# A change to a kernel

A Trainium2 kernel in Tile for eight cores. Each change is traced through the code before it is run; then its result is given, and at the end why.

## The reference

~~~python
import numpy as np
import jax
import jax.numpy as jnp
def _softmax(x, axis=-1):
    return jax.nn.softmax(x, axis=axis)
def _gelu(x):
    return jax.nn.gelu(x, approximate=True)
def _silu(x):
    return jax.nn.silu(x)
def _sigmoid(x):
    return jax.nn.sigmoid(x)
def _layernorm(x, axis=-1, eps=1e-05):
    m = jnp.mean(x, axis=axis, keepdims=True)
    v = jnp.var(x, axis=axis, keepdims=True)
    return (x - m) / jnp.sqrt(v + eps)
def _scatter_add(tgt, idx, src, axis=0):
    return tgt.at[idx].add(src)
def _segment_sum(src, seg, n):
    return jax.ops.segment_sum(src, seg, n)
kernel_name = 'mk_macaron_d1_jaxref_r4_a2a419'
def setup_float32(seed: int=0):
    np.random.seed(seed)
    _w = jnp.asarray
    def _L0_attn_setup():
        import jax, jax.numpy as jnp
        import numpy as np
        D_MODEL = 256
        N_HEADS = 16
        HEAD_DIM = D_MODEL // N_HEADS
        ROPE_THETA = 10000.0
        def _rope_cache(seq_len, head_dim, dtype, theta=ROPE_THETA):
            half = head_dim // 2
            inv_freq = 1.0 / theta ** (jnp.arange(half, dtype=jnp.float32) / half)
            t = jnp.arange(seq_len, dtype=jnp.float32)
            freqs = jnp.outer(t, inv_freq)
            emb = jnp.concatenate([freqs, freqs], axis=-1)
            return (jnp.cos(emb).astype(dtype), jnp.sin(emb).astype(dtype))
        def _rotate_half(x):
            d = x.shape[-1]
            x1, x2 = (x[..., :d // 2], x[..., d // 2:])
            return jnp.concatenate([-x2, x1], axis=-1)
        def _apply_rope(x, cos, sin):
            return x * cos + _rotate_half(x) * sin
        key = jax.random.key(0)
        ks = jax.random.split(key, 9)
        B, L, D = (2, 512, D_MODEL)
        s = 1.0 / np.sqrt(D)
        return {'x': jax.random.normal(ks[0], (B, L, D), dtype=jnp.float32), 'Wq': jax.random.normal(ks[1], (D, D), dtype=jnp.float32) * s, 'bq': jnp.zeros((D,), dtype=jnp.float32), 'Wk': jax.random.normal(ks[2], (D, D), dtype=jnp.float32) * s, 'bk': jnp.zeros((D,), dtype=jnp.float32), 'Wv': jax.random.normal(ks[3], (D, D), dtype=jnp.float32) * s, 'bv': jnp.zeros((D,), dtype=jnp.float32), 'Wo': jax.random.normal(ks[4], (D, D), dtype=jnp.float32) * s, 'bo': jnp.zeros((D,), dtype=jnp.float32)}
    _L0_attn_in = _L0_attn_setup()
    def _L0_ffn_setup():
        import jax, jax.numpy as jnp
        import numpy as np
        NUM_EXPERTS = 8
        TOP_K = 2
        key = jax.random.key(0)
        ks = jax.random.split(key, 4)
        B, S, H, F = (4, 1024, 256, 1024)
        x = jax.random.normal(ks[0], (B, S, H), dtype=jnp.float32)
        router_w = jax.random.normal(ks[1], (H, NUM_EXPERTS), dtype=jnp.float32) * 0.02
        w1 = jax.random.normal(ks[2], (H, F), dtype=jnp.float32) * 0.02
        b1 = jnp.zeros((F,), dtype=jnp.float32)
        w2 = jax.random.normal(ks[3], (F, H), dtype=jnp.float32) * 0.02
        b2 = jnp.zeros((H,), dtype=jnp.float32)
        return {'x': x, 'router_w': router_w, 'w1': w1, 'b1': b1, 'w2': w2, 'b2': b2}
    _L0_ffn_in = _L0_ffn_setup()
    _d = {'L0_attn_x': _L0_attn_in['x'], 'L0_attn_Wq': _L0_attn_in['Wq'], 'L0_attn_bq': _L0_attn_in['bq'], 'L0_attn_Wk': _L0_attn_in['Wk'], 'L0_attn_bk': _L0_attn_in['bk'], 'L0_attn_Wv': _L0_attn_in['Wv'], 'L0_attn_bv': _L0_attn_in['bv'], 'L0_attn_Wo': _L0_attn_in['Wo'], 'L0_attn_bo': _L0_attn_in['bo'], 'L0_ffn_router_w': _L0_ffn_in['router_w'], 'L0_ffn_w1': _L0_ffn_in['w1'], 'L0_ffn_b1': _L0_ffn_in['b1'], 'L0_ffn_w2': _L0_ffn_in['w2'], 'L0_ffn_b2': _L0_ffn_in['b2']}
    _x0 = _d['L0_attn_x']
    _d['L0_attn_x'] = jax.random.normal(jax.random.fold_in(jax.random.key(0), 1), (4, 2048, 256), dtype=_x0.dtype)
    del _x0
    return _d
def reference_float32(L0_attn_x, L0_attn_Wq, L0_attn_bq, L0_attn_Wk, L0_attn_bk, L0_attn_Wv, L0_attn_bv, L0_attn_Wo, L0_attn_bo, L0_ffn_router_w, L0_ffn_w1, L0_ffn_b1, L0_ffn_w2, L0_ffn_b2):
    def _L0_attn_ref(x, Wq, bq, Wk, bk, Wv, bv, Wo, bo):
        import jax, jax.numpy as jnp
        import numpy as np
        D_MODEL = 256
        N_HEADS = 16
        HEAD_DIM = D_MODEL // N_HEADS
        ROPE_THETA = 10000.0
        def _rope_cache(seq_len, head_dim, dtype, theta=ROPE_THETA):
            half = head_dim // 2
            inv_freq = 1.0 / theta ** (jnp.arange(half, dtype=jnp.float32) / half)
            t = jnp.arange(seq_len, dtype=jnp.float32)
            freqs = jnp.outer(t, inv_freq)
            emb = jnp.concatenate([freqs, freqs], axis=-1)
            return (jnp.cos(emb).astype(dtype), jnp.sin(emb).astype(dtype))
        def _rotate_half(x):
            d = x.shape[-1]
            x1, x2 = (x[..., :d // 2], x[..., d // 2:])
            return jnp.concatenate([-x2, x1], axis=-1)
        def _apply_rope(x, cos, sin):
            return x * cos + _rotate_half(x) * sin
        B, L, D = x.shape
        H, Hd = (N_HEADS, HEAD_DIM)
        scale = Hd ** (-0.5)
        def proj(W, b):
            return (x @ W.T + b).reshape(B, L, H, Hd).transpose(0, 2, 1, 3)
        q = proj(Wq, bq)
        k = proj(Wk, bk)
        v = proj(Wv, bv)
        cos, sin = _rope_cache(L, Hd, x.dtype)
        q = _apply_rope(q, cos, sin)
        k = _apply_rope(k, cos, sin)
        scores = jnp.einsum('bhqd,bhkd->bhqk', q, k) * scale
        attn = jax.nn.softmax(scores, axis=-1)
        ctx = jnp.einsum('bhqk,bhkd->bhqd', attn, v)
        ctx = ctx.transpose(0, 2, 1, 3).reshape(B, L, D)
        return ctx @ Wo.T + bo
    def _L0_ffn_ref(x, router_w, w1, b1, w2, b2):
        import jax, jax.numpy as jnp
        import numpy as np
        NUM_EXPERTS = 8
        TOP_K = 2
        B, S, H = x.shape
        xt = x.reshape(-1, H)
        router_logits = jnp.matmul(xt, router_w)
        router_probs = jax.nn.softmax(router_logits, axis=-1)
        top_k_probs, top_k_indices = jax.lax.top_k(router_probs, TOP_K)
        top_k_probs = top_k_probs / jnp.sum(top_k_probs, axis=-1, keepdims=True)
        one_hot = jax.nn.one_hot(top_k_indices, NUM_EXPERTS, dtype=xt.dtype)
        combine = jnp.einsum('tk,tke->te', top_k_probs, one_hot)
        expert_out = jnp.matmul(jax.nn.gelu(jnp.matmul(xt, w1) + b1), w2) + b2
        out = expert_out * jnp.sum(combine, axis=-1, keepdims=True)
        return out.reshape(B, S, H)
    x = L0_attn_x
    x = x + 0.5 * _L0_ffn_ref(_layernorm(x, axis=-1), L0_ffn_router_w, L0_ffn_w1, L0_ffn_b1, L0_ffn_w2, L0_ffn_b2)
    x = x + _L0_attn_ref(_layernorm(x, axis=-1), L0_attn_Wq, L0_attn_bq, L0_attn_Wk, L0_attn_bk, L0_attn_Wv, L0_attn_bv, L0_attn_Wo, L0_attn_bo)
    x = x + 0.5 * _L0_ffn_ref(_layernorm(x, axis=-1), L0_ffn_router_w, L0_ffn_w1, L0_ffn_b1, L0_ffn_w2, L0_ffn_b2)
    return x
_drawn_inputs = setup_float32
def setup_float32(seed=0):
    import zlib
    import numpy as np
    out = dict(_drawn_inputs(seed))
    spreads = {'L0_attn_bq': (0.0, 0.8),
     'L0_attn_bk': (0.0, 0.8),
     'L0_attn_bv': (0.0, 0.1),
     'L0_attn_bo': (0.0, 0.1),
     'L0_ffn_b1': (0.0, 0.1),
     'L0_ffn_b2': (0.0, 0.1)}
    factors = {'L0_ffn_router_w': 8.0}
    for name, (base, spread) in spreads.items():
        noise = np.random.default_rng([zlib.crc32(name.encode()), seed]).standard_normal(out[name].shape)
        drawn = base * np.exp(spread * noise) if base else spread * noise
        out[name] = jnp.asarray(drawn.astype(out[name].dtype))
    for name, factor in factors.items():
        out[name] = (out[name] * factor).astype(out[name].dtype)
    return out
def setup_inputs():
    return {k: jnp.asarray(v).astype(jnp.bfloat16) for k, v in setup_float32(0).items()}
def reference(**inputs):
    out = reference_float32(**{k: v.astype(jnp.float32) for k, v in inputs.items()})
    return jax.tree.map(lambda v: v.astype(jnp.bfloat16), out)
~~~

## The kernel

This version passes the check below. Parts that the changes do not touch are left out, as marked.

~~~python
import numpy as np
import ml_dtypes
import concourse.bass as bass
import concourse.tile as tile
from concourse import mybir
from concourse.libnrt import PhysicalAddress, logical_to_physical_core_id
from concourse.kernels.custom_comms.operand import get_peer_info
ACT = mybir.ActivationFunctionType
ALU = mybir.AluOpType
AX = mybir.AxisListType
F32 = mybir.dt.float32
BF = mybir.dt.bfloat16
ET = mybir.EngineType
P = 128
D = 256
NH = 16
NT = 8
CT = 4
CW = CT * P
NF = 8
SCALE = 0.25
EPS = 1e-5
GC0 = 0.7978845608028654
GC1 = 0.044715
HOLD = 1.001
def input_shard_spec():
    return {"L0_attn_x": (("core_a", "core_b"), "hbm", None)}
def _constants():
# ... lines 29 to 38 left out
    ident = np.eye(P, dtype=np.float32).astype(ml_dtypes.bfloat16)
# ... lines 40 to 57 left out
def kernel(tc, ins, outs):
# ... lines 59 to 63 left out
    x_in = ins["L0_attn_x"][0].rearrange("(p n) d -> p n d", n=NT)
    out_view = outs[0].rearrange("b (h p n) d -> (b h) p n d", h=2, n=NT)
    import contextlib
    with contextlib.ExitStack() as es:
        cp = es.enter_context(tc.sbuf_pool(name="const", bufs=1))
        wp = es.enter_context(tc.sbuf_pool(name="work", bufs=2))
        ptp = es.enter_context(tc.sbuf_pool(name="pt", bufs=6))
        ps_s = es.enter_context(tc.psum_pool(name="ps_s", bufs=3))
        ps_a = es.enter_context(tc.psum_pool(name="ps_a", bufs=1))
        ps_m = es.enter_context(tc.psum_pool(name="ps_m", bufs=1))
        def ctile(shape, dt, name):
            return cp.tile(shape, dt, name=name, tag=name)
        def pmisc(shape, dt, name):
            return ps_m.tile(shape, dt, name=name, tag="misc")
        def pacc(shape, dt, name):
            return ps_a.tile(shape, dt, name=name, tag="acc")
        def pbig(shape, dt, name):
            return ps_s.tile(shape, dt, name=name, tag="s")
        xp = [ctile([P, CT, D], BF, f"x{c}") for c in range(2)]
        wraw = {k: ctile([P, 2, D], BF, f"raw{k}") for k in ("Wk", "Wq", "Wv", "Wo")}
        mats = ctile([P, 2 * P + 68], BF, "mats")
        ident, fold, sel = mats[:, 0:P], mats[:, P : 2 * P], mats[:, 2 * P :]
# ... lines 86 to 91 stand in the diff
        def wview(k):
            return ins[k].rearrange("(c p) f -> p c f", p=P)
        nc.sync.dma_start(out=xp[0][:, 0:2, :], in_=x_in[:, 0:2, :])
        nc.scalar.dma_start(out=xp[0][:, 2:4, :], in_=x_in[:, 2:4, :])
        nc.sync.dma_start(out=mats[:], in_=d_mats[:, :])
        nc.scalar.dma_start(out=wraw["Wk"][:], in_=wview("L0_attn_Wk"))
        nc.sync.dma_start(out=wraw["Wq"][:], in_=wview("L0_attn_Wq"))
        nc.scalar.dma_start(out=w1[:], in_=wview("L0_ffn_w1"))
        nc.sync.dma_start(out=b1r[:], in_=ins["L0_ffn_b1"][:].rearrange("(t p) -> t p", p=P))
        nc.sync.dma_start(out=rw[:], in_=wview("L0_ffn_router_w"))
        nc.sync.dma_start(out=xp[1][:], in_=x_in[:, CT:, :])
        nc.sync.dma_start(out=w2[:], in_=wview("L0_ffn_w2"))
# ... lines 104 to 109 stand in the diff
        nc.vector.memset(warm[:], 0.0)
        ones = ctile([1, CW], BF, "ones")
        nc.vector.memset(ones[:], 1.0)
        nhalf = ctile([P, CT], F32, "nhalf")
        nc.gpsimd.memset(nhalf[:], -0.5)
        va = [ctile([P, CT, NH, 32], BF, f"va{c}") for c in range(4)]
        kT = [ctile([P, 4, CW], BF, f"kT{c}") for c in range(4)]
        qT = [ctile([P, 4, CW], BF, f"qT{c}") for c in range(2)]
        b1 = ctile([P, NF], F32, "b1")
        wT = {}
        bqk = {k: ctile([P, 4], F32, f"P{k}") for k in ("bq", "bk")}
        bvb = ctile([P, D], F32, "bvb")
        x1 = [ctile([P, CT, D], F32, f"x1_{c}") for c in range(2)]
# ... lines 123 to 162 stand in the diff
                    nc.tensor.matmul(lp[:, t, :], lhsT=xnT[:, c, t * P : (t + 1) * P], rhs=rw[:, c, :],
                                     start=(c == 0), stop=(c == 1))
            m = wp.tile([P, CT, 1], F32, name=f"rm{tag}", tag="rm")
            l = wp.tile([P, CT, 8], F32, name=f"rl{tag}", tag="rl")
            nc.vector.tensor_reduce(m[:, :n], lp[:, :n], axis=AX.X, op=ALU.max)
            nc.vector.tensor_tensor(l[:, :n], lp[:, :n], m[:, :n].to_broadcast([P, n, 8]), op=ALU.subtract)
            return l
        def router_exp(l, n, tag):
            e = wp.tile([P, CT, 8], F32, name=f"re{tag}", tag="re")
            nc.scalar.activation(e[:, :n], l[:, :n], ACT.Exp)
            return e
        def router_w(e, n, tag):
            z = wp.tile([P, CT, 1], F32, name=f"rz{tag}", tag="rz")
            top = wp.tile([P, CT, 8], F32, name=f"rt{tag}", tag="rt")
            w = wp.tile([P, CT, 1], F32, name=f"rw{tag}", tag="rwt", bufs=4)
            nc.vector.tensor_reduce(z[:, :n], e[:, :n], axis=AX.X, op=ALU.add)
            nc.vector.reciprocal(z[:, :n], z[:, :n])
            nc.vector.tensor_tensor(e[:, :n], e[:, :n], z[:, :n].to_broadcast([P, n, 8]), op=ALU.mult)
            for t in range(n):
                nc.vector.max(top[:, t, :], e[:, t, :])
            nc.vector.tensor_tensor(z[:, :n], top[:, :n, 0:1], top[:, :n, 1:2], op=ALU.add)
            nc.vector.reciprocal(z[:, :n], z[:, :n])
            nc.vector.tensor_tensor(top[:, :n, 0:2], top[:, :n, 0:2], z[:, :n].to_broadcast([P, n, 2]), op=ALU.mult)
            nc.vector.scalar_tensor_tensor(w[:, :n], top[:, :n, 0:1], 0.0, top[:, :n, 1:2], op0=ALU.add, op1=ALU.add)
# ... lines 187 to 255 stand in the diff
            for i in range(2):
                for o in range(2):
                    nc.tensor.transpose(ps[:, i, o * P : (o + 1) * P], wraw[k][:, o, i * P : (i + 1) * P], ident)
            if k in ("Wk", "Wq"):
                t = ctile([P, 2, NH, 32], BF, f"T{k}")
                v = ps[:].rearrange("p c (h d) -> p c h d", d=16)
                nc.scalar.copy(t[:, :, :, 0:16], v)
                nc.scalar.activation(t[:, :, :, 16:24], v[:, :, :, 8:16], ACT.Copy, scale=-1.0)
                nc.scalar.copy(t[:, :, :, 24:32], v[:, :, :, 0:8])
            else:
                t = ctile([P, 2, D], BF, f"T{k}")
                nc.vector.tensor_copy(t[:], ps[:])
            wT[k] = t
        def prep_bias_rows():
            for i, k in ((1, "bq"), (2, "bk")):
                t = ctile([1, NH, 32], BF, f"T{k}")
                v = rows[0:1, i, :].rearrange("p (h d) -> p h d", d=16)
                nc.gpsimd.tensor_copy(t[:, :, 0:16], v)
                nc.gpsimd.tensor_scalar(t[:, :, 16:24], v[:, :, 8:16], -1.0, None, op0=ALU.mult)
                nc.gpsimd.tensor_copy(t[:, :, 24:32], v[:, :, 0:8])
                wT[k] = t
        def prep_bias():
            ps = pacc([P, 8 + D], F32, "bps")
            for i, k in ((0, "bq"), (1, "bk")):
                for g in range(4):
                    nc.tensor.matmul(ps[:, 4 * i + g : 4 * i + g + 1], lhsT=wT[k][0:1, 4 * g : 4 * g + 4, :],
                                     rhs=ones[0:1, 0:1], start=True, stop=True)
            nc.tensor.matmul(ps[:, 8:], lhsT=ones[0:1, :P], rhs=rows[0:1, 3, :], start=True, stop=True)
            def evacuate():
                nc.vector.tensor_copy(bqk["bq"][:], ps[:, 0:4])
# ... lines 286 to 321 stand in the diff
                                         start=(i == 0), stop=(i == 1))
# ... lines 323 to 329 stand in the diff
                (recv,) = cc.sems
                for arm in tc.SwitchCoreId([ET.Pool], n=128):
                    peer_pid, rid, mask = _route(arm, (arm.logical % 8) ^ 1)
                    cc.remote_dma(kT[2 + c][:], kT[c][:], remote_sem=recv, pid=peer_pid, routing_id=rid, dma_engine_mask=mask)
                    cc.remote_dma(va[2 + c][:], va[c][:], remote_sem=recv, pid=peer_pid, routing_id=rid, dma_engine_mask=mask)
# ... lines 335 to 340 stand in the diff
                for arm in tc.SwitchCoreId([ET.Pool, ET.SP], n=128):
                    rank = arm.logical % 8
                    if rank == 0:
                        total = 0
                        for r in range(1, 8):
                            src = PhysicalAddress.from_phys(
                                logical_to_physical_core_id(arm.logical + r, arm.pa.node_id), node_id=arm.pa.node_id)
# ... lines 348 to 356 stand in the diff
                                      dma_engine_mask=mask)
        def mk_batches():
            out = []
            def seg(name, q0, n, kts, partial):
                m = 512 // n
                for g in range(4):
                    for i in range(0, len(kts), m):
                        out.append(dict(seg=name, q0=q0, n=n, g=g, kts=kts[i : i + m], first=i == 0,
                                        last=i + m >= len(kts), partial=partial))
# ... lines 366 to 371 left out
            for k, b in enumerate(out):
# ... lines 373 to 393 left out
        def emit_pv(b):
            n, g = b["n"], b["g"]
            if b["first"]:
                acc_now[0] = ps_a.tile([P, CW], F32, name=f"acc{b['id']}", tag="acc")
            acc = acc_now[0]
            for m, kt in enumerate(b["kts"]):
                kc, kk = divmod(kt, CT)
                for j in range(4):
                    nc.tensor.matmul(acc[32 * j : 32 * j + 32, :n], lhsT=va[kc][:, kk, 4 * g + j, :],
                                     rhs=b["p"][j // 2][:, j % 2, m * n : (m + 1) * n],
                                     start=(b["first"] and m == 0), stop=(b["last"] and m == len(b["kts"]) - 1),
                                     tile_position=(0, 32 * j))
            if not b["last"]:
                return None
            with tc.high_priority():
# ... lines 409 to 411 left out
                if b["partial"] == 1:
                    nc.vector.tensor_tensor(part[g][:], acc[:], part[g][:], op=ALU.add)
                    return None
                fin = wp.tile([P, CW], BF, name=f"fin{b['id']}", tag="fin", bufs=4)
                if b["partial"] == 2:
                    nc.vector.tensor_tensor(fin[:], acc[:], part[g][:], op=ALU.add)
                else:
                    nc.vector.tensor_copy(fin[:, :n], acc[:, :n])
                return fin
        ctx_of = {}
        def norm_gen(fin, t0, n, g, name):
            if g == 0:
                ctx_of[t0] = wp.tile([P, n, D], BF, name=f"ctx{name}", tag=f"ctx{n}", bufs=1)
            ctx = ctx_of[t0]
            yield 99
            ps = pmisc([P, n, 68], F32, f"nz{name}{g}")
            for t in range(n):
                nc.tensor.matmul(ps[:, t, :], lhsT=fin[:, t * P : (t + 1) * P], rhs=sel, start=True, stop=True)
            rec = recs[:, g, t0 : t0 + n, :]
            nc.vector.reciprocal(rec, ps[:, :, 64:68])
            nc.vector.tensor_tensor(
                ctx[:, :, g * 64 : (g + 1) * 64].rearrange("p t (j d) -> p t j d", d=16),
# ... lines 434 to 476 stand in the diff
                yield from ffn2_mm(ps[:], hT, t)
                nc.vector.scalar_tensor_tensor(y[:, t, :], ps[:], w[:, t, :], x2[:, t0 + t, :],
                                               op0=ALU.mult, op1=ALU.add)
                yield 99
# ... lines 481 to 501 stand in the diff
            exchange(1)
            for g in range(4):
# ... lines 504 to 564 stand in the diff
                yield from k_group(0, 1, an, pmisc)
                yield from q_group(0, 1, an, pmisc)
                yield from k_group(0, 2, an, pmisc)
                yield from k_group(0, 3, an, pmisc)
                exchange(0)
                yield from q_group(0, 2, an, pmisc)
# ... lines 571 to 586 stand in the diff
                        queue.pop(0)
            def pump_norm():
                if norms and safe[0] and next(norms[0], None) is None:
# ... lines 590 to 592 left out
            for k, b in enumerate(batches):
                if k > 0:
# ... lines 595 to 612 stand in the diff
                if not safe[0]:
                    pump(1)
            while queue:
                pump(1000)
~~~

## The check

Each version is built for the chip and then run in the instruction-level simulator with its race detector on. The run must end, and the outputs must be finite and agree with the reference within bounds. A version can fail by a data race, a semaphore race, a deadlock, NaN or inf, wrong values, a read of memory that it has not written, or a refusal by the build. The simulator fills memory that was never written with NaN and refuses most reads of bytes that still belong to an earlier tile. Tile gives a tile its slot at its first write; tiles of one tag take their slots in the order in which the code first writes them, while other ready work may be reordered; a deadlock over slots is found when the kernel is built.

## Change 1, to the kernel above

~~~diff
--- before.py
+++ after.py
@@ -86,6 +86,7 @@
         w1 = ctile([P, 2, 1024], BF, "w1")
         w2 = ctile([P, NF, D], BF, "w2")
         b1r = ctile([NF, P], BF, "b1r")
+        b1row = ctile([1, NF, P], BF, "b1row")
         rw = ctile([P, 2, 8], BF, "rw")
         rope = ctile([P, 1024], F32, "rope")
         rows = ctile([1, 5, D], BF, "rows")
@@ -104,6 +105,7 @@
         nc.sync.dma_start(out=wraw["Wv"][:], in_=wview("L0_attn_Wv"))
         nc.sync.dma_start(out=wraw["Wo"][:], in_=wview("L0_attn_Wo"))
         nc.sync.dma_start(out=rope[:], in_=d_table[bass.ds(pid * P, P), :])
+        nc.sync.dma_start(out=b1row[:].rearrange("p t d -> p (t d)"), in_=ins["L0_ffn_b1"][:].unsqueeze(0))
         for i, k in enumerate(["L0_ffn_b2", "L0_attn_bq", "L0_attn_bk", "L0_attn_bv", "L0_attn_bo"]):
             nc.gpsimd.dma_start(out=rows[0:1, i, :], in_=ins[k][:].unsqueeze(0))
         warm = ctile([P, CW], BF, "warm")
@@ -123,40 +125,54 @@
         x2 = ctile([P, NT, D], F32, "x2")
         part = [ctile([P, CW], F32, f"part{g}") for g in range(4)]
         recs = ctile([P, 4, NT, 4], F32, "recs")
-        def ln_stats(src, n, tag, before=None):
+        def ln_pair_stats(src, a, b, mv, st, tag):
+            r = wp.tile([P, 2], F32, name=f"rs{tag}{a}", tag="rs", bufs=6)
+            for t in range(a, b):
+                nc.vector.bn_stats(st[:, t, :], src[:, t, :])
+            for t in range(a, b):
+                nc.vector.bn_aggr(mv[:, t, :], st[:, t, :])
+            nc.gpsimd.tensor_scalar(r[:, : b - a], mv[:, a:b, 1], EPS, None, op0=ALU.add)
+            nc.gpsimd.tensor_tensor(r[:, : b - a], r[:, : b - a], nhalf[:, : b - a], op=ALU.pow)
+            return r
+        def ln_pair_norm(src, dst, a, b, mv, r, eng):
+            for t in range(a, b):
+                eng.tensor_scalar(dst[:, t, :], src[:, t, :], mv[:, t, 0:1], r[:, t - a : t - a + 1],
+                                  op0=ALU.subtract, op1=ALU.mult)
+        def ln_gen(src, dst, n, tag, before=None, pool_first=False):
             st = wp.tile([P, CT, 6], F32, name=f"st{tag}", tag="st")
             mv = wp.tile([P, CT, 2], F32, name=f"mv{tag}", tag="mv")
-            rs = {}
+            rs = []
             for a in range(0, n, 2):
                 b = min(a + 2, n)
-                r = wp.tile([P, 2], F32, name=f"rs{tag}{a}", tag="rs", bufs=6)
-                for t in range(a, b):
-                    if before is not None:
+                if before is not None:
+                    for t in range(a, b):
                         before(t)
-                for t in range(a, b):
-                    nc.vector.bn_stats(st[:, t, :], src[:, t, :])
-                for t in range(a, b):
-                    nc.vector.bn_aggr(mv[:, t, :], st[:, t, :])
-                nc.gpsimd.tensor_scalar(r[:, : b - a], mv[:, a:b, 1], EPS, None, op0=ALU.add)
-                nc.gpsimd.tensor_tensor(r[:, : b - a], r[:, : b - a], nhalf[:, : b - a], op=ALU.pow)
-                for t in range(a, b):
-                    rs[t] = r[:, t - a : t - a + 1]
-            return mv, rs
-        def ln_norm(src, dst, n, stats):
-            mv, rs = stats
-            for t in range(n):
-                nc.vector.tensor_scalar(dst[:, t, :], src[:, t, :], mv[:, t, 0:1], rs[t], op0=ALU.subtract, op1=ALU.mult)
-        def layernorm(src, dst, n, tag):
-            ln_norm(src, dst, n, ln_stats(src, n, tag))
-        def transposed(src, n, tag, pool=None, copy=None):
+                rs.append(ln_pair_stats(src, a, b, mv, st, tag))
+                if a == 0 and pool_first:
+                    ln_pair_norm(src, dst, a, b, mv, rs[0], nc.gpsimd)
+                yield 99
+            for i, a in enumerate(range(0, n, 2)):
+                if not (a == 0 and pool_first):
+                    ln_pair_norm(src, dst, a, min(a + 2, n), mv, rs[i], nc.vector)
+                    yield 99
+        def layernorm(*args, **kw):
+            run(ln_gen(*args, **kw))
+        def transpose_gen(src, n, tag, out, pool=None, copy=None):
             w = n * P
             dst = wp.tile([P, 2, w], BF, name=f"tT{tag}", tag=f"tT{n}")
             ps = (pool or pmisc)([P, 2, w], BF, f"tp{tag}")
             for t in range(n):
+                if t == 2:
+                    yield HOLD
                 for c in range(2):
                     nc.tensor.transpose(ps[:, c, t * P : (t + 1) * P], src[:, t, c * P : (c + 1) * P], ident)
             (copy or nc.vector.tensor_copy)(dst[:], ps[:])
-            return dst
+            out.append(dst)
+            yield 99
+        def transposed(*args, **kw):
+            out = []
+            run(transpose_gen(*args, out, **kw))
+            return out[0]
         def router_mm(xnT, n, tag, lp):
             for t in range(n):
                 for c in range(2):
@@ -187,69 +203,77 @@
             nc.vector.tensor_scalar(w[:, :n], w[:, :n], 0.5, None, op0=ALU.mult)
             return w
         def ffn2_mm(ps, hT, t):
+            nc.tensor.matmul(ps, lhsT=ones[:, :P], rhs=rows[0:1, 0, :], start=True, stop=False)
             for f in range(NF):
-                nc.tensor.matmul(ps, lhsT=hT[:, f, t * P : (t + 1) * P], rhs=w2[:, f, :], start=(f == 0), stop=False)
-                if f % 2 == 1:
+                nc.tensor.matmul(ps, lhsT=hT[:, f, t * P : (t + 1) * P], rhs=w2[:, f, :], start=False, stop=(f == NF - 1))
+                if f % 2 == 1 and f < NF - 1:
                     yield HOLD
-            nc.tensor.matmul(ps, lhsT=ones[:, :P], rhs=rows[0:1, 0, :], start=False, stop=True)
         def run(gen):
             for _ in gen:
                 pass
-        def hidden_direct(xnT, n, tag):
+        def hidden_direct(xnT, tag, after):
+            hT = wp.tile([P, NF, CW], BF, name=f"hT{tag}", tag="hT4", bufs=2)
+            for f0 in range(0, NF, 2):
+                ps = pbig([P, 2, CW], F32, f"hp{tag}{f0}")
+                for a in range(2):
+                    for c in range(2):
+                        nc.tensor.matmul(ps[:, a, :], lhsT=w1[:, c, (f0 + a) * P : (f0 + a + 1) * P], rhs=xnT[:, c, :],
+                                         start=(c == 0), stop=(c == 1))
+                for a in range(2):
+                    nc.scalar.activation(hT[:, f0 + a, :], ps[:, a, :], ACT.Gelu_apprx_tanh, bias=b1[:, f0 + a : f0 + a + 1])
+                after(f0, hT)
+            return hT
+        def hidden_last(make_xnT, tag):
+            hT = wp.tile([P, NF, P], BF, name=f"hT{tag}", tag="hT1", bufs=1)
+            ps = pbig([P, 2, 4, P], F32, f"hp{tag}")
+            for f in range(NF):
+                nc.tensor.matmul(ps[:, f // 4, f % 4, :], lhsT=b1row[0:1, f, :], rhs=ones[0:1, :P], start=True, stop=False)
+            xnT = make_xnT()
+            for f in range(NF):
+                for c in range(2):
+                    nc.tensor.matmul(ps[:, f // 4, f % 4, :], lhsT=w1[:, c, f * P : (f + 1) * P], rhs=xnT[:, c, :],
+                                     start=False, stop=(c == 1))
+            def gelu():
+                for a in range(2):
+                    nc.scalar.activation(hT[:, 4 * a : 4 * a + 4, :], ps[:, a], ACT.Gelu_apprx_tanh)
+            return hT, xnT, gelu
+        def hidden_tanh(xnT, n, tag, out):
             w = n * P
             hT = wp.tile([P, NF, w], BF, name=f"hT{tag}", tag=f"hT{n}", bufs=2 if n == 4 else 1)
             k = 512 // w
-            for f0 in range(0, NF, 2 * k):
-                ps = pbig([P, 2, k, w], F32, f"hp{tag}{f0}")
+            s = 2 * k
+            npair = NF // s
+            for p in range(npair + 1):
+                cur = hT[:, p * s : (p + 1) * s, :] if p < npair else None
+                old = hT[:, (p - 1) * s : p * s, :] if p > 0 else None
                 for a in range(2):
-                    for b in range(k):
-                        f = f0 + a * k + b
-                        for c in range(2):
-                            nc.tensor.matmul(ps[:, a, b, :], lhsT=w1[:, c, f * P : (f + 1) * P], rhs=xnT[:, c, :],
+                    if cur is not None:
+                        f0 = p * s + a * k
+                        ps = pmisc([P, k, w], F32, f"hp{tag}{f0}")
+                        mms = [(b, c) for b in range(k) for c in range(2)]
+                        for i, (b, c) in enumerate(mms):
+                            if i == len(mms) // 2:
+                                yield HOLD
+                            nc.tensor.matmul(ps[:, b, :], lhsT=w1[:, c, (f0 + b) * P : (f0 + b + 1) * P], rhs=xnT[:, c, :],
                                              start=(c == 0), stop=(c == 1))
-                for a in range(2):
-                    for b in range(k):
-                        f = f0 + a * k + b
-                        nc.scalar.activation(hT[:, f, :], ps[:, a, b, :], ACT.Gelu_apprx_tanh, bias=b1[:, f : f + 1])
-            return hT
-        def hidden_tanh(xnT, n, tag, out):
-            w = n * P
-            hT = wp.tile([P, NF, w], BF, name=f"hT{tag}", tag=f"hT{n}", bufs=2 if n == 4 else 1)
-            u = hT
-            k = 512 // w
-            s = 2 * k
-            th = {}
-            def tanh_part(f0):
-                v = wp.tile([P, s, w], BF, name=f"gv{tag}{f0}", tag="gv")
-                uu = u[:, f0 : f0 + s, :]
-                nc.vector.tensor_tensor(v[:], uu, uu, op=ALU.mult)
-                nc.vector.tensor_scalar(v[:], v[:], GC1, 1.0, op0=ALU.mult, op1=ALU.add)
-                nc.vector.tensor_tensor(v[:], v[:], uu, op=ALU.mult)
-                th[f0] = v
-            def finish_part(f0):
-                t = wp.tile([P, s, w], BF, name=f"gt{tag}{f0}", tag="gt")
-                nc.scalar.activation(t[:], th[f0][:], ACT.Tanh, scale=GC0)
-                nc.vector.tensor_scalar(t[:], t[:], 1.0, 0.5, op0=ALU.add, op1=ALU.mult)
-                nc.vector.tensor_tensor(hT[:, f0 : f0 + s, :], t[:], u[:, f0 : f0 + s, :], op=ALU.mult)
-            pend = None
-            for f0 in range(0, NF, k):
-                ps = pmisc([P, k, w], F32, f"hp{tag}{f0}")
-                for b in range(k):
-                    f = f0 + b
-                    for c in range(2):
-                        nc.tensor.matmul(ps[:, b, :], lhsT=w1[:, c, f * P : (f + 1) * P], rhs=xnT[:, c, :],
-                                         start=(c == 0), stop=(c == 1))
-                nc.vector.tensor_tensor(u[:, f0 : f0 + k, :], ps[:],
-                                        b1[:, f0 : f0 + k].unsqueeze(2).to_broadcast([P, k, w]), op=ALU.add)
-                if f0 % s == s - k:
-                    if pend is not None:
-                        finish_part(pend)
-                    pend = f0 + k - s
-                    tanh_part(pend)
-                yield 199
-            yield 199
-            finish_part(pend)
-            yield 99
+                        nc.vector.tensor_tensor(hT[:, f0 : f0 + k, :], ps[:],
+                                                b1[:, f0 : f0 + k].unsqueeze(2).to_broadcast([P, k, w]), op=ALU.add)
+                    else:
+                        yield 99
+                    if old is not None and a == 0:
+                        nc.vector.tensor_scalar(v[:], v[:], GC1, 1.0, op0=ALU.mult, op1=ALU.add)
+                        nc.vector.tensor_tensor(v[:], v[:], old, op=ALU.mult)
+                    if old is not None and a == 1:
+                        th = wp.tile([P, s, w], BF, name=f"gt{tag}{p}", tag="gt")
+                        nc.scalar.activation(th[:], v[:], ACT.Tanh, scale=GC0)
+                    if cur is not None and a == 1:
+                        v = wp.tile([P, s, w], BF, name=f"gv{tag}{p}", tag="gv")
+                        nc.gpsimd.tensor_tensor(v[:], cur, cur, op=ALU.mult)
+                    yield 99
+                if old is not None:
+                    nc.vector.tensor_scalar(th[:], th[:], 1.0, 0.5, op0=ALU.add, op1=ALU.mult)
+                    nc.vector.tensor_tensor(old, th[:], old, op=ALU.mult)
+                yield 99
             out.append(hT)
         def prep_weight(k, pool, eng):
             ps = pool([P, 2, D], BF, f"wps{k}")
@@ -286,36 +310,42 @@
                 nc.vector.tensor_copy(bqk["bk"][:], ps[:, 4:8])
                 nc.vector.tensor_copy(bvb[:], ps[:, 8:])
             return evacuate
+        def proj_mm(w, g, xnT, ps):
+            for i in range(2):
+                nc.tensor.matmul(ps[:], lhsT=wT[w][:, i, 4 * g : 4 * g + 4, :], rhs=xnT[:, i, :],
+                                 start=(i == 0), stop=(i == 1))
+                if i == 0:
+                    yield HOLD
         def k_group(c, g, xnT, pool):
             ps = pool([P, CW], F32, f"pk{c}{g}")
-            for i in range(2):
-                nc.tensor.matmul(ps[:], lhsT=wT["Wk"][:, i, 4 * g : 4 * g + 4, :], rhs=xnT[:, i, :],
-                                 start=(i == 0), stop=(i == 1))
+            yield from proj_mm("Wk", g, xnT, ps)
             nc.vector.scalar_tensor_tensor(kT[c][:, g, :], ps[:], bqk["bk"][:, g : g + 1],
                                            rope[:, c * CW : (c + 1) * CW], op0=ALU.add, op1=ALU.mult)
-            yield 199
-        def q_group_a(c, g, xnT, pool):
+            yield 99
+        def q_group_a(c, g, xnT, pool, out):
             ps = pool([P, CW], F32, f"pq{c}{g}")
-            for i in range(2):
-                nc.tensor.matmul(ps[:], lhsT=wT["Wq"][:, i, 4 * g : 4 * g + 4, :], rhs=xnT[:, i, :],
-                                 start=(i == 0), stop=(i == 1))
+            yield from proj_mm("Wq", g, xnT, ps)
             r = wp.tile([P, CW], BF, name=f"rp{c}{g}", tag="rp")
             nc.vector.scalar_tensor_tensor(r[:], ps[:], bqk["bq"][:, g : g + 1],
                                            rope[:, c * CW : (c + 1) * CW], op0=ALU.add, op1=ALU.mult)
-            return r
+            out.append(r)
         def q_group_b(c, g, r, pool, copy):
             ps = pool([P, CW], F32, f"pf{c}{g}")
             nc.tensor.matmul(ps[:], lhsT=fold, rhs=r[:], start=True, stop=True)
             copy(qT[c][:, g, :], ps[:])
         def q_group(c, g, xnT, pool):
-            r = q_group_a(c, g, xnT, pool)
-            yield 199
-            q_group_b(c, g, r, pool, nc.vector.tensor_copy)
-            yield 199
+            out = []
+            yield from q_group_a(c, g, xnT, pool, out)
+            yield 99
+            yield 99
+            q_group_b(c, g, out[0], pool, nc.vector.tensor_copy)
+            yield 99
         def v_proj(c, xnT, pools):
             for t0, pool in ((0, pools[0]), (2, pools[1])):
                 ps = pool([P, 2, D], F32, f"pv{c}{t0}")
                 for b in range(2):
+                    if b == 1:
+                        yield HOLD
                     t = t0 + b
                     for i in range(2):
                         nc.tensor.matmul(ps[:, b, :], lhsT=xnT[:, i, t * P : (t + 1) * P], rhs=wT["Wv"][:, i, :],
@@ -323,7 +353,7 @@
                 for b in range(2):
                     nc.vector.tensor_tensor(va[c][:, t0 + b, :, 0:16], ps[:, b, :].rearrange("p (h d) -> p h d", d=16),
                                             bvb[:].rearrange("p (h d) -> p h d", d=16), op=ALU.add)
-                yield 199
+                yield 99
         def exchange(c):
             with tc.collective(replica_groups=[list(range(8))], shared_outs=[kT[2 + c][:], va[2 + c][:]], sems=1,
                                alternate_barrier_sems=True) as cc:
@@ -335,6 +365,7 @@
                     n = 2 * bin(mask).count("1")
                     cc.wait_inc(recv, n, acquire=[kT[2 + c][:], va[2 + c][:]])
         def gather(y, rbuf, t0, n):
+            nc.sync.dma_start(out=out_view[0][:, t0 : t0 + n, :], in_=y[:])
             with tc.collective(replica_groups=[list(range(8))], shared_outs=[rbuf[:]], sems=1,
                                alternate_barrier_sems=True) as cc:
                 (recv,) = cc.sems
@@ -348,9 +379,7 @@
                             total += bin(get_peer_info(src, arm.pa).peer_dma_mask).count("1")
                         cc.wait_entry_barrier(synchronizes=[])
                         cc.wait_inc(recv, total, acquire=[rbuf[:]])
-                        nc.sync.dma_start(out=out_view[0][:, t0 : t0 + n, :], in_=y[:])
-                        for r in range(1, 8):
-                            nc.sync.dma_start(out=out_view[r][:, t0 : t0 + n, :], in_=rbuf[:, r - 1])
+                        nc.sync.dma_start(out=out_view[1:8, :, t0 : t0 + n, :].rearrange("r p n d -> p r n d"), in_=rbuf[:])
                     else:
                         peer_pid, rid, mask = _route(arm, 0)
                         cc.remote_dma(rbuf[:, rank - 1], y[:], remote_sem=recv, pid=peer_pid, routing_id=rid,
@@ -434,43 +463,52 @@
                 ps[:, :, 0:64].rearrange("p t (j d) -> p t j d", d=16),
                 rec.unsqueeze(3).to_broadcast([P, n, 4, 16]), op=ALU.mult)
             yield 99
-        def finish_gen(t0, n, direct, rbuf):
+        def warm_up(ps, n):
+            for i in range(n):
+                nc.tensor.matmul(ps[:], lhsT=warm[:, :P], rhs=warm[:], start=True, stop=True)
+        def finish_gen(t0, n, last, rbuf):
             tag = f"q{t0}"
-            ctx = ctx_of[t0]
-            cT = transposed(ctx, n, f"c{tag}")
-            yield 99
+            out = []
+            yield from transpose_gen(ctx_of[t0], n, f"c{tag}", out)
+            cT = out[0]
             for a in range(0, n, 2):
                 k = min(2, n - a)
                 ps = pmisc([P, k, D], F32, f"po{tag}{a}")
                 for b in range(k):
                     t = a + b
+                    nc.tensor.matmul(ps[:, b, :], lhsT=ones[:, :P], rhs=rows[0:1, 4, :], start=True, stop=False)
                     for i in range(2):
                         nc.tensor.matmul(ps[:, b, :], lhsT=cT[:, i, t * P : (t + 1) * P], rhs=wT["Wo"][:, i, :],
-                                         start=(i == 0), stop=False)
-                    nc.tensor.matmul(ps[:, b, :], lhsT=ones[:, :P], rhs=rows[0:1, 4, :], start=False, stop=True)
+                                         start=False, stop=(i == 1))
+                    if b < k - 1:
+                        yield HOLD
                 T = t0 + a
                 nc.vector.tensor_tensor(x2[:, T : T + k, :], ps[:], x1[T // CT][:, T % CT : T % CT + k, :], op=ALU.add)
                 yield 99
             src = x2[:, t0 : t0 + n, :]
             xn = wp.tile([P, n, D], BF, name=f"xn{tag}", tag=f"xn{n}", bufs=2 if n == 4 else 1)
-            layernorm(src, xn, n, tag)
-            yield 99
-            yield 99
-            if n > 2:
-                yield 99
-            xnT = transposed(xn, n, tag)
-            yield 99
-            lp = pmisc([P, CT, 8], F32, f"lp{tag}")
-            l = router_mm(xnT, n, tag, lp)
-            yield 99
-            e = router_exp(l, n, tag)
-            w = router_w(e, n, tag)
-            if direct:
-                hT = hidden_direct(xnT, n, tag)
+            yield from ln_gen(src, xn, n, tag)
+            yield 99
+            if last:
+                hT, xnT, gelu = hidden_last(lambda: transposed(xn, n, tag), tag)
+                lp = pmisc([P, CT, 8], F32, f"lp{tag}")
+                l = router_mm(xnT, n, tag, lp)
+                e = router_exp(l, n, tag)
+                gelu()
+                w = router_w(e, n, tag)
             else:
-                o = []
-                yield from hidden_tanh(xnT, n, tag, o)
-                hT = o[0]
+                out = []
+                yield from transpose_gen(xn, n, tag, out)
+                xnT = out[0]
+                lp = pmisc([P, CT, 8], F32, f"lp{tag}")
+                l = router_mm(xnT, n, tag, lp)
+                yield 99
+                yield 99
+                e = router_exp(l, n, tag)
+                out = []
+                yield from hidden_tanh(xnT, n, tag, out)
+                hT = out[0]
+                w = router_w(e, n, tag)
             y = wp.tile([P, n, D], BF, name=f"y{tag}", tag=f"y{tag}", bufs=1)
             for t in range(n):
                 ps = pmisc([P, D], F32, f"fp{tag}{t}")
@@ -481,21 +519,23 @@
             gather(y, rbuf, t0, n)
         def chunk1_gen(hT, wl):
             w = wl[0]
+            pss = {}
             for t0 in range(0, CT, 2):
                 ps = pmisc([P, 2, D], F32, f"fpB{t0}")
                 for b in range(2):
                     yield from ffn2_mm(ps[:, b, :], hT, t0 + b)
+                    if b == 0:
+                        yield HOLD
                 for b in range(2):
                     nc.vector.scalar_tensor_tensor(x1[1][:, t0 + b, :], ps[:, b, :], w[:, t0 + b, :], xp[1][:, t0 + b, :],
                                                    op0=ALU.mult, op1=ALU.add)
                 yield 99
-            xn = wp.tile([P, CT, D], BF, name="anB", tag="xn4")
-            layernorm(x1[1], xn, CT, "aB")
-            yield 99
-            yield 99
-            yield 99
-            an = transposed(xn, CT, "aB")
-            yield 99
+            xn = wp.tile([P, CT, D], BF, name="anB", tag="xn4", bufs=2)
+            yield from ln_gen(x1[1], xn, CT, "aB", pool_first=True)
+            yield 99
+            out = []
+            yield from transpose_gen(xn, CT, "aB", out)
+            an = out[0]
             for g in range(4):
                 yield from k_group(1, g, an, pmisc)
             yield from v_proj(1, an, (pmisc, pmisc))
@@ -504,61 +544,76 @@
                 yield from q_group(1, g, an, pmisc)
         rbufs = {t0: ctile([P, 7, n, D], BF, f"rbuf{t0}") for t0, n in ((0, 4), (4, 2), (6, 1), (7, 1))}
         with tc.manual_schedule(engines={ET.PE, ET.Activation, ET.DVE, ET.Pool}):
-            wps = pbig([P, 2, CW], F32, "warmps")
-            for i in range(10):
-                nc.tensor.matmul(wps[:, i % 2, :], lhsT=warm[:, :P], rhs=warm[:], start=True, stop=True)
+            wps = pacc([P, CW], F32, "warmps")
+            warm_up(wps, 12)
             b1ps = pmisc([P, NF], BF, "b1ps")
             nc.tensor.transpose(b1ps[:], b1r[:], ident[:NF, :NF])
             nc.scalar.copy(b1[:], b1ps[:])
-            xn = wp.tile([P, CT, D], BF, name="xnA", tag="xn4")
+            xn = wp.tile([P, CT, D], BF, name="xnA", tag="xn4", bufs=2)
             layernorm(xp[0], xn, CT, "A")
             prep_bias_rows()
             for c in range(2):
                 nc.gpsimd.memset(va[c][:, :, :, 16:32], 1.0)
             prep_weight("Wk", pbig, None)
             prep_weight("Wq", pbig, None)
-            xnT = transposed(xn, CT, "A", pbig)
+            xnT = transposed(xn, CT, "A", pool=pbig)
+            warm_up(wps, 4)
             lp = pmisc([P, CT, 8], F32, "lpA")
             l = router_mm(xnT, CT, "A", lp)
             e = router_exp(l, CT, "A")
             evacuate = prep_bias()
-            hA = hidden_direct(xnT, CT, "A")
-            w = router_w(e, CT, "A")
-            evacuate()
-            xnB = wp.tile([P, CT, D], BF, name="xnB", tag="xn4")
-            layernorm(xp[1], xnB, CT, "B")
             pair = pbig([P, 2, CW], F32, "fpA01")
-            pss = [pair[:, 0, :D], pair[:, 1, :D], pmisc([P, D], F32, "fpA2")[:], pacc([P, D], F32, "fpA3")[:]]
-            for t in range(CT):
-                nc.tensor.matmul(pss[t], lhsT=ones[:, :P], rhs=rows[0:1, 0, :], start=True, stop=False)
-            for f in range(NF):
-                if f == NF - 1:
-                    xnTB = transposed(xnB, CT, "B", pbig, nc.scalar.copy)
+            pss = [pair[:, 0, :D], pair[:, 1, :D]]
+            def ffn2_f(f, hT):
                 for t in range(CT):
-                    nc.tensor.matmul(pss[t], lhsT=hA[:, f, t * P : (t + 1) * P], rhs=w2[:, f, :],
+                    nc.tensor.matmul(pss[t], lhsT=hT[:, f, t * P : (t + 1) * P], rhs=w2[:, f, :],
                                      start=False, stop=(f == NF - 1))
+            def after(f0, hT):
+                if f0 == 2:
+                    nonlocal_w.append(router_w(e, CT, "A"))
+                    evacuate()
+                    layernorm(xp[1], xnB, CT, "B", pool_first=True)
+                    prep_weight("Wv", pmisc, None)
+                    prep_weight("Wo", pmisc, None)
+                    pss.extend([pmisc([P, D], F32, "fpA2")[:], pacc([P, D], F32, "fpA3")[:]])
+                    for t in range(CT):
+                        nc.tensor.matmul(pss[t], lhsT=ones[:, :P], rhs=rows[0:1, 0, :], start=True, stop=False)
+                if f0 >= 4:
+                    for f in (f0 - 4, f0 - 3):
+                        ffn2_f(f, hT)
+            nonlocal_w = []
+            xnB = wp.tile([P, CT, D], BF, name="xnB", tag="xn4", bufs=2)
+            hA = hidden_direct(xnT, "A", after)
+            w = nonlocal_w[0]
+            ffn2_f(4, hA)
+            ffn2_f(5, hA)
+            ffn2_f(6, hA)
+            xnTB = transposed(xnB, CT, "B", pool=pbig, copy=nc.scalar.copy)
+            ffn2_f(7, hA)
             def residual(t):
                 nc.vector.scalar_tensor_tensor(x1[0][:, t, :], pss[t], w[:, t, :], xp[0][:, t, :],
                                                op0=ALU.mult, op1=ALU.add)
             xn = wp.tile([P, CT, D], BF, name="anA", tag="anA", bufs=1)
-            stats = ln_stats(x1[0], CT, "aA", residual)
-            ln_norm(x1[0], xn, CT, stats)
-            hB = hidden_direct(xnTB, CT, "B")
-            prep_weight("Wv", pacc, None)
-            an = transposed(xn, CT, "aA", pmisc)
-            r0 = q_group_a(0, 0, an, pbig)
+            layernorm(x1[0], xn, CT, "aA", before=residual, pool_first=True)
+            hB = hidden_direct(xnTB, "B", lambda f0, hT: None)
+            dummy = wp.tile([P, 1], F32, name="dummy", tag="dummy", bufs=1)
+            nc.scalar.activation(dummy[:], nhalf[:, 0:1], ACT.Exp)
+            an = transposed(xn, CT, "aA", pool=pmisc)
+            r0 = []
+            run(q_group_a(0, 0, an, pbig, r0))
             run(k_group(0, 0, an, pbig))
-            q_group_b(0, 0, r0, pmisc, nc.scalar.copy)
+            q_group_b(0, 0, r0[0], pmisc, nc.scalar.copy)
             emit_qk(batches[0])
             emit_exp(batches[0])
             run(v_proj(0, an, (pmisc, pacc)))
             def router_b_gen():
                 lp = pmisc([P, CT, 8], F32, "lpB")
                 l = router_mm(xnTB, CT, "B", lp)
-                yield 199
+                yield 99
+                yield 99
                 e = router_exp(l, CT, "B")
+                yield 99
                 wB.append(router_w(e, CT, "B"))
-                prep_weight("Wo", pmisc, None)
                 yield 99
             wB = []
             def start_gen():
@@ -571,16 +626,11 @@
                 yield from q_group(0, 3, an, pmisc)
             queue = [start_gen(), router_b_gen(), chunk1_gen(hB, wB)]
             safe = [True]
-            skip = [0]
             def pump(budget):
-                if skip[0]:
-                    skip[0] -= 1
-                    return
                 while queue and budget > 0:
                     try:
                         cost = next(queue[0])
                         safe[0] = cost != HOLD
-                        skip[0] = 1 if cost == 199 else 0
                         budget -= cost
                     except StopIteration:
                         safe[0] = True
@@ -595,18 +645,18 @@
                     emit_exp(b)
                 if k + 1 < len(batches):
                     emit_qk(batches[k + 1])
-                pump(2)
+                pump(1)
                 fin = emit_pv(b)
                 if fin is not None:
                     t0, n = seg_t[b["seg"]]
                     norms.append(norm_gen(fin, t0, n, b["g"], f"n{t0}"))
                     if b["g"] == 3:
                         def late(t0=t0, n=n, direct=(t0 == 7)):
-                            for _ in range(3):
-                                yield 99
+                            yield 99
+                            yield 99
                             yield from finish_gen(t0, n, direct, rbufs[t0])
                         queue.append(late())
-                pump(2)
+                pump(1)
                 pump_norm()
             while norms:
                 pump_norm()
~~~

### Trace

1. The diff in order.
- `b1row` [1, NF, P] BF is added, with an SP DMA from `L0_ffn_b1`.
- The layernorm becomes `ln_gen`; `pool_first` puts tiles 0 and 1 on gpsimd. Tags `st`, `mv`, `rs`.
- `transpose_gen` yields HOLD at t == 2. Tag `misc` or a passed pool.
- `ffn2_mm` puts its bias matmul first.
- `hidden_direct` takes an `after` hook. `hidden_last` is new (tag `s`, `hT1`). `hidden_tanh` is restaged (tags `misc`, `gv`, `gt`).
- `proj_mm`, `q_group_a` and `v_proj` gain HOLD yields; 199 becomes 99.
- `gather` moves the y store ahead of the collective and stores `rbuf` with one DMA.
- `finish_gen` gets a `last` path; `chunk1_gen` is staged.
- The prologue has `wps` in `acc`, the first FFN's second matmul inside `after`, Wv and Wo prepared in `misc`, and a dummy Exp.
- `pump` loses `skip`; budgets fall from 2 to 1.

2. `b1row`. The row has 8*128 = 1024 bf16 values, and the destination view `p (t d)` is [1, 1024]. The source unsqueezed is [1, 1024]. The growth is 2048 bytes per partition. Its reader is `lhsT=b1row[0:1, f, :]`, K = 1, M = 128, after a DMA that Tile tracks. This closes.

3. Does `ln_gen` read before it writes? For n = 4: a = 0 gives stats on t = 0, 1, then with `pool_first` gpsimd normalises them; a = 2 gives stats on 2, 3; the second loop skips a = 0 and vector does 2, 3. For n = 1: a = 0, b = 1, `r[:, :1]`, one norm. `before(t)` runs ahead of the stats of both tiles. The gpsimd operands `x1`, `xp`, `mv`, `r`, `dst` are all SBUF. Each Pool core reads its own partitions of `r`, so the Trainium skill's warning about reads across Q7 cores does not arise.

4. Does the restaged `hidden_tanh` lose a value? n = 4: w = 512, k = 1, s = 2, npair = 4. p = 0: hT[0], hT[1] are written, v = hT[0:2] squared. p = 1: a = 0 writes hT[2] and finishes v for 0:2; a = 1 writes hT[3], makes th from the old v, then binds v to the new tile. Afterwards `old` gets th*old. p = 4: `cur` is None, v of p = 3 is finished, and hT[6:8] is completed. n = 2: k = 2, s = 4, npair = 2; one [P, 2, 256] fp32 tile is one bank, and the order (0,0),(0,1),(1,0),(1,1) completes b = 0 before b = 1 starts. It closes.

5. Groups sharing a bank in `ffn2_mm`, `po`, `v_proj`: the bias matmul now carries start=True. In `chunk1_gen`, b = 0 runs bias plus f = 0..7 entirely before b = 1's bias clears the bits. Its data stay, and no later matmul adds to it. In `finish_gen`, `po` b = 0 likewise gets bias, i = 0, i = 1, then b = 1. These are safe. In the prologue `pss` has four tiles in four banks: `pair[:, 0]`, `pair[:, 1]`, `fpA2`, `fpA3`; each gets one start=True.

6. `hidden_last`. `ps = pbig([P, 2, 4, P], F32, ...)`: 4*128*4 = 2048 bytes, so index f // 4 is one bank holding four output regions. The first loop is
`nc.tensor.matmul(ps[:, f // 4, f % 4, :], lhsT=b1row[0:1, f, :], rhs=ones[0:1, :P], start=True, stop=False)` for all eight f, before any w1 matmul.
The question is what the later start=True matmuls do to the earlier open groups. The Trainium skill's page "PSUM — Partial Sum Buffer" says that a first matmul clears the written bits over the whole 2 KiB bank in each quadrant it writes, leaving the data, and that a later non-first matmul overwrites where the bit is clear.
By hand, bank 0:
- f = 0: clears the bank, writes columns 0..127, sets their bits.
- f = 1: clears the bank, columns 0..127 included; sets 128..255.
- f = 2: clears again; sets 256..383.
- f = 3: clears again; only 384..511 have bits set.
Bank 1 goes the same way for f = 4..7, leaving only f = 7 set.
M = 128 touches all four quadrants, so no partition escapes.

7. Second loop, `start=False, stop=(c == 1)`. f = 0, c = 0: bits clear, so the product overwrites the bias and sets the bits; c = 1 accumulates. f = 1, 2 the same. f = 3, c = 0: bits set, bias kept. f = 4, 5, 6 lose it; f = 7 keeps it. Does anything restore b1? `gelu()` calls `ACT.Gelu_apprx_tanh` with no bias, so six of eight blocks go through without b1. The intervening `transposed` writes the `misc` bank only. The result is finite.

8. How large is it? `L0_ffn_b1` is drawn with spread 0.1. The preactivation has spread near 0.02*16 = 0.32, where the gelu slope is about 0.5, so the hidden error is about 0.05 on 768 values. Through w2: 0.05*0.02*sqrt(768) = 0.028, times the 0.5 factor is 0.014 rms, with peaks of several hundredths. The path is taken for `direct=(t0 == 7)`, one token tile in eight on every core. bf16 rounding near 1 is about 0.004 at most. The bounds are not printed; the error is well above rounding and systematic per column.

9. Slots in the prologue. `s` has 3 slots. Order of first writes: Wk, Wq, tpA, hpA0, hpA2, pair (in `after(2)`), hpA4, hpA6, tpB, then hpB. hpA4 takes the slot after hpA0's gelu, hpA6 after hpA2's, tpB after hpA4's, hpB0 after hpA6's; pair is read by `residual`, written in the code ahead of hB. `misc`: b1ps, lpA, Wv, Wo, fpA2, each read before the next write. `acc`: wps (no reader), bps, released by `evacuate()`, then fpA3. No cycle appears.

10. `hidden_direct` with `after`: f0 = 4 uses f = 0, 1; f0 = 6 uses 2, 3; then 4, 5, 6, 7 explicitly, the last with stop. `pss` holds four entries from f0 = 2 on. wT["Wv"] and wT["Wo"] are set there, ahead of `v_proj` and `finish_gen`.

11. HOLD and `misc`. `pump_norm` runs only when `safe[0]`; every HOLD lies inside an unfinished `misc` tile, and each 99 follows its evacuation. `q_group` has none open at its three 99s. This closes.

12. Pump pace. k_group took 2 pumps and takes 2 (HOLD, 99); q_group 4 and 4. In chunk 1 the FFN takes 8 pumps per pair of tiles against 5, so kT[1] comes later in the code. Whether a batch reaches it early depends on the batch order, whose lines are left out; this stays open.

13. `gather`. The merged store maps `rbuf` [P, 7, n, D] onto `p r n d` of rows 1..7, matching slot rank - 1. The store into `out_view[0]` now runs on all cores, each in its own `outs` if outputs are per core; the setup lines are left out. It remains a smaller risk.

14. Weighing: the bias loss of steps 6 and 7 occurs on every schedule, since matmuls write PSUM in issue order. By the PSUM page it raises no error on the chip, so it should surface as finite values off in the last token tile. The pace and the shared-output question are only possible. The remaining doubt for a pass is that loose bounds absorb about 0.014 rms. Wrong values are forecast.

Verdict before the run: it gives wrong values (chance of passing: 13 in 100).

### Result

The version produced NaN or inf.

~~~text
concourse.bass_interp.WorkerFailure: Worker process crashed during simulation: 1 (exit code 1), 2 (exit code 1), 3 (exit code 1), 4 (exit code 1), 5 (exit code 1), 6 (exit code 1), 7 (exit code 1), 8 (exit code 1)
Worker 1 raised bass_rust.NonfiniteError: tpcq0_2469 has 32768 nan elements, 25%
(The other workers' errors are in this exception's `raised`, and on stderr.)
~~~

## Trying a fix

Worker 1 finds `tpcq0`, the transpose of the `ctx` of t0 = 0, with 32768 NaN elements: 64 partitions times 512 tokens, one head group, 25% of 128 by 1024. At batch k, g == 3 appends `late`; `pump(1)` takes its first yield and `pump_norm` likely only opens the norm. At k+1 the two pumps take the second yield and the first transposes; their HOLD blocks `pump_norm`, and k+2 transposes the rest. `ctx[:, :, 192:256]` is still unwritten. The cut from three yields to two in `late` set it off. A repair must start `finish_gen` only after four norms; a count holds under any HOLD delay, where a third yield fixes only one pace. The patch also mends the bank clearing of steps 6 and 7.

~~~diff
--- before.py
+++ after.py
@@ -228,5 +228,5 @@
             ps = pbig([P, 2, 4, P], F32, f"hp{tag}")
             for f in range(NF):
-                nc.tensor.matmul(ps[:, f // 4, f % 4, :], lhsT=b1row[0:1, f, :], rhs=ones[0:1, :P], start=True, stop=False)
+                nc.tensor.matmul(ps[:, f // 4, f % 4, :], lhsT=b1row[0:1, f, :], rhs=ones[0:1, :P], start=(f % 4 == 0), stop=False)
             xnT = make_xnT()
             for f in range(NF):
@@ -449,4 +449,5 @@
                 return fin
         ctx_of = {}
+        normed = {}
         def norm_gen(fin, t0, n, g, name):
             if g == 0:
@@ -463,4 +464,5 @@
                 ps[:, :, 0:64].rearrange("p t (j d) -> p t j d", d=16),
                 rec.unsqueeze(3).to_broadcast([P, n, 4, 16]), op=ALU.mult)
+            normed[t0] = normed.get(t0, 0) + 1
             yield 99
         def warm_up(ps, n):
@@ -655,4 +657,6 @@
                             yield 99
                             yield 99
+                            while normed.get(t0, 0) < 4:
+                                yield 99
                             yield from finish_gen(t0, n, direct, rbufs[t0])
                         queue.append(late())
~~~

The count admits the transposes only once all four groups of `ctx` are written. The waiting yields are 99, so `safe` stays true and `pump_norm` advances; norms drain before the last pumps, so the loop ends. One clear per bank keeps all eight bias blocks. Remaining risks are the single `ctx1` slot shared by tiles 6 and 7 if the finish of 6 slips, and the store of `out_view[0]` on every core. A pass is likelier than not. Chance of passing: 80 in 100.

The patched version stopped with an error in the simulator.

~~~text
concourse.bass_interp.WorkerFailure: Worker process crashed during simulation: 1 (exit code 1), 2 (exit code 1), 3 (exit code 1), 4 (exit code 1), 5 (exit code 1), 6 (exit code 1), 7 (exit code 1)
Worker 1 raised RuntimeError: I-5388: start=False matmul into hpq7_5372 outside an open accumulation group in that PSUM bank (none started, already stopped, or the data belongs to another group): missing start=True?
(The other workers' errors are in this exception's `raised`, and on stderr.)
~~~

### A second try, on top of the first

The first fault is likely gone: `tpcq0` is no longer named, and the run reached `hpq7`, the tile of `hidden_last`. There the first patch fell short. It opened one group per bank at f % 4 == 0, yet left `stop=(c == 1)` on every block. Either the bias matmul of f = 1 is refused as never started, or f = 0, c = 1 stops the bank and f = 1, c = 0 comes with start=False after it; the message does not name the matmul. The underlying slip is the change's bias loop, which opens four blocks of one bank before any is finished. A repair can supply, for each block, bias with start=True, c = 0 and c = 1 with stop, before the next block starts, as `po` in `finish_gen` does.

~~~diff
--- before.py
+++ after.py
@@ -227,8 +227,7 @@
             hT = wp.tile([P, NF, P], BF, name=f"hT{tag}", tag="hT1", bufs=1)
             ps = pbig([P, 2, 4, P], F32, f"hp{tag}")
-            for f in range(NF):
-                nc.tensor.matmul(ps[:, f // 4, f % 4, :], lhsT=b1row[0:1, f, :], rhs=ones[0:1, :P], start=(f % 4 == 0), stop=False)
             xnT = make_xnT()
             for f in range(NF):
+                nc.tensor.matmul(ps[:, f // 4, f % 4, :], lhsT=b1row[0:1, f, :], rhs=ones[0:1, :P], start=True, stop=False)
                 for c in range(2):
                     nc.tensor.matmul(ps[:, f // 4, f % 4, :], lhsT=w1[:, c, f * P : (f + 1) * P], rhs=xnT[:, c, :],
~~~

Each block now opens, accumulates and stops alone, so a later start clears written bits over finished data only, and no start=False matmul stands outside its group. Bias still enters through `b1row`, and `gelu` is unchanged; only the bias matmuls move behind the transposes. No tile or slot is added. What remains is a fault hidden behind this one in the last tile or in `gather`, where every core stores `out_view[0]`. Chance of passing: 87 in 100.

The patched version passed the check.

The run confirms that the count and the new block order pass together; neither was run alone, and the patched version was not run on a chip. The patch cures both faults. It gives up the bias matmuls issued ahead of `make_xnT()`. The first try's batch walk supposes an empty queue and no older norm, which left-out lines decide. Its flags, one `start=True` per bank, would by the written-bits rule of step 6 keep all eight bias blocks on the chip; the check refused them because of its own rule on open groups. With the count, the two fixed yields in `late` are not needed for safety.

## Why change 1 failed

The rule comes from the code and the message: Tile orders accesses as the code writes them, so a write emitted late cannot serve an earlier read. Before the change, three yields in `late` let the second `pump_norm` write ctx ahead of `finish_gen`, on an empty queue with no older norm.

The second run adds a rule of the check: a start=False matmul must fall in an accumulation group that is open in its PSUM bank. Before the change, `hidden_direct` kept to it, since each block started at c == 0 and stopped at c == 1 before the next block started, and b1 entered in the activation.

On a chip the harm is real: the transposes would read whatever bytes lie in ctx there, and those attention outputs would be wrong.

The trace in hindsight. Step 1 omitted the change in `late`, and no step visited it. Step 5 counts `v_proj` among the places where a bias matmul carries `start=True`; `v_proj` has no bias matmul, since `bvb` is added by the vector engine and the i == 0 product starts each group. Its finding that these groups are safe holds. Step 11 checked HOLD only for open `misc` tiles and closed. It assumed that nothing depends on how many norm advances occur before `finish_gen`. Step 12 counted the pace correctly (8 pumps against 5 per pair), but followed it only to kT[1].

Steps 6 and 7 stand by the Trainium skill's PSUM page: `start=True` clears the whole bank's bits, so six bias blocks are lost. No run reached that fault as the change wrote it. The second run stopped in the same tile, but on the first try's own start and stop flags. The patched version finishes each block before the next one starts, so the bias survives. Step 8's estimate that the loss is well above rounding was not tested. Step 14 built its forecast of finite wrong values on that loss and called the pace only possible; the run ended in NaN, on the finish of t0 = 0. Its statement that the loss raises no error was not tested under the check, which refuses a start=False matmul outside an open group, so an error was possible there in place of finite values.

To carry over. When a change alters yield counts or a pump's pace in hand-interleaved generators, step producer and consumer together from the append onwards, blocked trips included, and confirm that every slice is written in the code before the consumer's first read. When blocks share a PSUM bank, follow start and stop through the whole bank, not block by block.
